# A change to a kernel

A Trainium2 kernel in raw Bass. Each change is traced through the code before it is run; then its result is given, and at the end why.

## The inputs

From the reference program:

~~~python
kernel_name = 'mk_xattn_ffn_d2_seqx_r8_28faa9'
~~~

The reference program's inputs, by name, type and shape:

~~~text
x: float32 [4, 512, 128]
ctx_1024: float32 [4, 77, 128]
mask_BxSxS2_ik0: int32 [4, 512, 77]
L0_xattn_fm_w: float32 [8, 8]
L0_xattn_fm_b: float32 [8]
L0_xattn_fc_w: float32 [128, 256]
L0_xattn_fc_b: float32 [128]
L0_ffn_gate_W: float32 [128, 8]
L0_ffn_W1: float32 [8, 128, 64]
L0_ffn_b1: float32 [8, 64]
L0_ffn_W2: float32 [8, 64, 128]
L0_ffn_b2: float32 [8, 128]
L0_ffn_Ws1: float32 [128, 64]
L0_ffn_bs1: float32 [64]
L0_ffn_Ws2: float32 [64, 128]
L0_ffn_bs2: float32 [128]
L0_ffn_route_scale: float32 []
L1_xattn_Wq: float32 [128, 128]
L1_xattn_bq: float32 [128]
L1_xattn_Wk: float32 [128, 128]
L1_xattn_bk: float32 [128]
L1_xattn_Wv: float32 [128, 128]
L1_xattn_bv: float32 [128]
L1_xattn_Wo: float32 [128, 128]
L1_xattn_bo: float32 [128]
L1_ffn_gate_w: float32 [8, 128]
L1_ffn_gate_up_w: float32 [8, 1024, 128]
L1_ffn_down_w: float32 [8, 128, 512]
~~~

## The kernel

This version passes the check below. Parts that the changes do not touch are left out, as marked.

~~~python
from contextlib import ExitStack
import concourse.bass as bass
from concourse import mybir
F32 = mybir.dt.float32
F32R = mybir.dt.float32r
BF16 = mybir.dt.bfloat16
I32 = mybir.dt.int32
ALU = mybir.AluOpType
ACT = mybir.ActivationFunctionType
AX = mybir.AxisListType
P = 128
NB, SEQ, D = 4, 512, 128
NI = SEQ // P
KEYS = 77
# ... lines 15 to 18 left out
E0, H0 = 8, 64
E1, F1 = 8, 512
WR = 3
NT = NB * NI
CH = 2
ROWS = NT * P
NBLK = CH * NT + E1 - 1
EPS = 1e-5
BIG = 3.0e38
SCALE = float(D) ** -0.5
UNROLL = 4
LOOP0 = 4
LOOP1 = LOOP0 + (NBLK - 1 - LOOP0) // UNROLL * UNROLL
# ... lines 32 to 38 stand in the diff
UNIT_GROUPS = ((0, 3), (3, 4), (4, 6), (6, 8))
def chunks_of_step(m):
    c = m - LAG
# ... lines 42 to 48 stand in the diff
    first = c * P // KEYS
    last = (c * P + chunk_rows(c) - 1) // KEYS
    return first, last + 1
def two_layer_kernel(nc, A, out):
    with ExitStack() as ctx:
        def sem(name):
            return ctx.enter_context(nc.semaphore(name))
        def sb(name, shape, dt=F32, at=ctx):
            return at.enter_context(nc.sbuf_tensor(name, shape, dt))
        ps = ctx.enter_context(nc.psum_tensor("ps", [P, 8, 512], F32))
        bank = [ps[:, i, :] for i in range(8)]
        x = sb("x", [P, NB, NI, D])
        xb = sb("xb", [P, NB, NI, D])
        xn = sb("xn", [P, NB, NI, D])
        xnT = sb("xnT", [P, NB, SEQ])
# ... lines 64 to 66 left out
        ident = sb("ident", [P, P])
# ... lines 68 to 72 left out
        fcT = sb("fcT", [P, 2, D])
        W1 = sb("W1", [P, E0 * H0])
        Ws1 = sb("Ws1", [P, H0])
        gate0 = sb("gate0", [P, E0])
# ... lines 77 to 84 left out
        gate1 = sb("gate1", [P, E1])
# ... lines 86 to 90 left out
        iota8 = sb("iota8", [P, NT, E0])
        sel = sb("sel", [3 * HEADS, 2, NC * P], BF16)
        selG = sb("selG", [3 * E0, 4, P], BF16)
        r_s = sb("r_s", [P, NT, E0])
        r_a = sb("r_a", [P, NT, E0])
        r_b = sb("r_b", [P, NT, E0])
# ... lines 97 to 102 stand in the diff
        wnat = sb("wnat", [P, 4, D], at=l0)
        wT = sb("wT", [P, 3, D], at=l0)
        bqkv = sb("bqkv", [P, 3], at=l0)
# ... lines 106 to 133 left out
        early.close()
        ex = sb("ex", [P, RING, SEQ], at=l0)
        rec = sb("rec", [P, UNITS, HH], at=l0)
# ... lines 137 to 142 stand in the diff
        prT = sb("prT", [KEYS, 2, SEQ])
        srec = sb("srec", [P, 2, NI])
        upn = sb("upn", [P, WR, 8, D])
        dnn = sb("dnn", [P, WR, F1])
        uphi = sb("uphi", [P, E1 * 2 * F1], F32R)
        uplo = sb("uplo", [P, E1 * 2 * F1], F32R)
        dnT = sb("dnT", [P, E1 * F1])
# ... lines 150 to 154 left out
        before = sb("before", [P, E1, E1])
# ... lines 156 to 171 left out
        m_pe = sb("m_pe", [P, CH, NT, E1])
        m_k = sb("m_k", [1, NBLK, E1])
        m_kf = sb("m_kf", [1, NBLK])
        blk_e = sb("blk_e", [1, NBLK], I32)
        m_pack = sb("m_pack", [1, NBLK])
        blk_es = sb("blk_es", [1, NBLK], I32)
        inv = sb("inv", [P, 2, NBLK])
# ... lines 179 to 209 stand in the diff
        ld_x = [load_sem(f"x{b}") for b in range(NB)]
        ld_ctx, ld_fm, ld_w, ld_small, ld_mask = (load_sem(n) for n in ("ctx", "fm", "w", "small", "mask"))
# ... lines 212 to 214 left out
        pool_ident, pool_const, pool_mask, pool_ind, pool_kb = (sem("pool_" + n) for n in ("ident", "const", "mask", "ind", "kb"))
        pool_xb, pool_var, pool_rstd, pool_q = (sem("pool_" + n) for n in ("xb", "var", "rstd", "q"))
# ... lines 217 to 221 left out
        dve_mv, dve_xn, pe_xT, xT_ready = sem("dve_mv"), sem("dve_xn"), sem("pe_xT"), sem("act_xT")
        pe_z, act_qhi, act_q, dve_q = sem("pe_z"), sem("act_qhi"), sem("act_q"), sem("dve_q")
        pe_max, dve_max, dve_nm, pe_nmT, act_nmT = (sem(n) for n in ("pe_max", "dve_max", "dve_nm", "pe_nmT", "act_nmT"))
        pe_sc, act_ex, pe_av, dve_on, pe_onT, act_onT, pe_fc = (
            sem(n) for n in ("pe_sc", "act_ex", "pe_av", "dve_on", "pe_onT", "act_onT", "pe_fc"))
        dve_x = sem("dve_x")
        pe_lg, act_lg, dve_g, pe_gT, dve_gT, pe_G, pe_h, act_h, dve_hg, pe_y = (
            sem(n) for n in ("pe_lg", "act_lg", "dve_g", "pe_gT", "dve_gT", "pe_G", "pe_h", "act_h", "dve_hg", "pe_y"))
        pe_s1, dve_s1, act_s1, pe_pT, act_pT, pe_o1 = (sem(n) for n in ("pe_s1", "dve_s1", "act_s1", "pe_pT", "act_pT", "pe_o1"))
        pe_upT, act_upT, dve_upT = sem("pe_upT"), sem("act_upT"), sem("dve_upT")
# ... lines 232 to 253 left out
        def _(sp):
# ... lines 255 to 267 left out
            sp.dma_start(W1[:, :].rearrange("d (e h) -> d e h", e=E0), A["L0_ffn_W1"].rearrange("e d h -> d e h")).then_inc(ld_small, 16)
            sp.dma_start(Ws1[:, :], A["L0_ffn_Ws1"]).then_inc(ld_small, 16)
            sp.dma_start(gate0[:, :], A["L0_ffn_gate_W"]).then_inc(ld_small, 16)
# ... lines 271 to 275 left out
            for t in range(3):
                sp.dma_start(b2[E0 * t:E0 * t + E0, :], A["L0_ffn_b2"]).then_inc(ld_small, 16)
# ... lines 278 to 280 left out
            sp.wait_ge(pe_fc, NB)
            sp.wait_ge(dve_on, len(UNIT_GROUPS) * NB)
            sp.wait_ge(act_onT, NB * NI)
# ... lines 284 to 289 left out
            for b in range(NB):
                sp.wait_ge(dve_xn, (3 * NB + b + 1) * NI)
                sp.dma_start(xn_dram[b * SEQ:(b + 1) * SEQ, :].rearrange("(i p) d -> p i d", p=P), xn[:, b, :, :]).then_inc(xn_stored, 16)
# ... lines 293 to 305 left out
        def wide(ap, *shape):
            return ap.to_broadcast(list(shape))
        @block.gpsimd
        def _(g):
# ... lines 310 to 355 left out
            for b in range(NB):
                for half in range(2):
                    if b == half == 0:
                        g.wait_ge(dve_kf, 4)
                    g.tensor_tensor(kblo[:, b, half, :].bitcast(F32R).rearrange("p (h k) -> p h k", h=HH),
                                    wide(kflo[:, half, b * KEYS:(b + 1) * KEYS].bitcast(F32).unsqueeze(1), P, HH, KEYS),
                                    wide(maskK[:, :].unsqueeze(2), P, HH, KEYS), ALU.mult).then_inc(pool_kb, 1)
# ... lines 363 to 411 left out
            def scatter(k):
                g.wait_ge(dve_y1, k + 1)
                g.indirect_dma_start(y_dram, bass.IndirectOffsetOnAxis(ap=dst_row[:, k:k + 1], axis=0),
                                     yb[:, k % 2, :], None).then_inc(scattered[k % 2], 16)
# ... lines 416 to 424 left out
        def _(v):
            link = [0]
            def step(ins):
                link[0] += 1
                ins.then_inc(dve_link, 1)
            def settle():
                v.wait_ge(dve_link, link[0])
            def layernorm_stats(b):
                for i in range(NI):
                    step(v.bn_stats(stats[:, b, i, :], x[:, b, i, :]))
                settle()
                for i in range(NI):
                    ins = v.bn_aggr(mv[:, b, i, :], stats[:, b, i, :])
                    if i < NI - 1:
                        step(ins)
                settle()
                ins.then_inc(dve_mv, 1)
            def layernorm_apply(k, b):
                v.wait_ge(pool_rstd, k * NB + b + 1)
# ... lines 444 to 469 stand in the diff
                settle()
                step(v.tensor_tensor(m[:, 0, t], m[:, 0, t], m[:, 5, t], ALU.mult))
                step(v.tensor_tensor(m[:, 2, t], m[:, 2, t], m[:, 5, t], ALU.mult))
                settle()
            v.wait_ge(ld_fm, 16 * N_FM)
            v.tensor_copy(fmrep[:, :, :], wide(fm[:, 0:HD].unsqueeze(1), HD, HEADS, HD)).then_inc(dve_c, 1)
# ... lines 476 to 481 left out
            for half in range(2):
                for s in range(2):
                    v.tensor_tensor(Wz[:, half, :, s, :], wide(fmT[:, 0:HD].unsqueeze(1), P, HH, HD),
                                    wide(mask16[:, s, half * HH:half * HH + HH].unsqueeze(2), P, HH, HD),
                                    ALU.mult).then_inc(dve_Wz, 1)
# ... lines 487 to 498 left out
            for b in range(NB):
                for half in range(2):
                    v.tensor_tensor(kbhi[:, b, half, :].rearrange("p (h k) -> p h k", h=HH),
                                    wide(kfhi[:, half, b * KEYS:(b + 1) * KEYS].bitcast(F32).unsqueeze(1), P, HH, KEYS),
                                    wide(maskK[:, :].unsqueeze(2), P, HH, KEYS), ALU.mult).then_inc(dve_kb, 1)
# ... lines 504 to 511 left out
            def max_of(b, j):
                i, half = divmod(j, 2)
                v.wait_ge(pe_max, b * 2 * NI + j + 1)
                v.tensor_reduce(mx[:, b % 2, i, half * HH:half * HH + HH].rearrange("p (a h) -> p a h", a=2),
                                ps[:, 4:6, 0:HK // 2].rearrange("p a (h k) -> p a h k", h=HH // 2),
                                AX.X, ALU.max).then_inc(dve_max, 1)
            def negate_max(b):
                v.wait_ge(dve_max, (b + 1) * 2 * NI)
# ... lines 520 to 528 left out
                v.tensor_tensor(nm[:, b % 2, :, 2, :], r, nm[:, b % 2, :, 1, :], ALU.subtract).then_inc(dve_nm, 1)
            def normalise(b, groups):
                v.wait_ge(pe_av, NJ * (b + 1))
                if b >= 1:
                    v.wait_ge(pe_onT, NI * b)
                for u0, u1 in groups:
                    av = bank[AV_BANKS[u0 // 3]][:, (u0 % 3) * UNIT:(u0 % 3 + u1 - u0) * UNIT]\
                        .rearrange("p (u h f) -> p u h f", u=u1 - u0, h=HH)
                    step(v.reciprocal(rec[:, u0:u1, :], av[:, :, :, FD]))
                    settle()
                    half, i = divmod(u0, NI)
# ... lines 540 to 547 stand in the diff
                step(v.reciprocal(r_s[:, t, :], r_s[:, t, :]))
# ... lines 549 to 555 stand in the diff
                step(v.tensor_tensor(g3r[:, t, :], r_o1[:, t, :], r_o2[:, t, :], ALU.add))
                settle()
                step(v.tensor_copy(g3[:, t, 0, :], g3r[:, t, :]))
                settle()
                step(v.tensor_tensor(g3r[:, t, :], g3r[:, t, :], g3[:, t, 0, :], ALU.subtract))
                settle()
# ... lines 562 to 567 stand in the diff
            for m in range(STEPS):
                b, j = divmod(m, NJ)
                if b >= 1 and j in (1, 2):
                    normalise(b - 1, UNIT_GROUPS[2 * j - 2:2 * j])
                if b + 1 < NB and j < 2 * NI:
# ... lines 573 to 594 stand in the diff
                        n = 4 * b + c
                        v.wait_ge(act_h, 5 * b + c + 1)
# ... lines 597 to 603 stand in the diff
                    v.tensor_tensor(x[:, b - 1, :, :].rearrange("p i d -> p (i d)"), bank[5 + (b - 1) % 2],
                                    xb[:, b - 1, :, :].rearrange("p i d -> p (i d)"), ALU.add).then_inc(dve_x, 1)
                    v.wait_ge(dve_x, NB + b)
                    layernorm_stats(b - 1)
# ... lines 608 to 614 stand in the diff
                s = sc[:, b % 2]
                step(v.tensor_tensor(s, bank[4 + b % 2][:, 0:NI * KEYS].rearrange("p (i k) -> p i k", i=NI),
                                     maskb[:, b, :].rearrange("p (i k) -> p i k", i=NI), ALU.add))
                settle()
                step(v.tensor_reduce(scm[:, b % 2, :], s, AX.X, ALU.max))
# ... lines 620 to 632 stand in the diff
                settle()
                v.wait_ge(pool_xb, 2 * NB + b + 1)
                for t in range(NI):
                    ins = v.scalar_tensor_tensor(out=x[:, b, t, :], in0=o[:, t // 2, t % 2, 0:D], scalar=srec[:, b % 2, t:t + 1],
                                                 in1=xb[:, b, t, :], op0=ALU.mult, op1=ALU.add)
                    if t < NI - 1:
                        step(ins)
                ins.then_inc(dve_x, 1)
# ... lines 641 to 656 stand in the diff
            step(v.tensor_copy(wgt[:, 0, :], r_m[:, 0, :]))
            step(v.tensor_copy(wgt[:, 1, :], r_m[:, 2, :]))
# ... lines 659 to 713 left out
            q, u, row, t0, t1 = inv[:, 0, :], inv[:, 1, :], row_f[:, 0, :], row_f[:, 1, :], row_f[:, 2, :]
# ... lines 715 to 723 left out
            v.tensor_copy(dst_row[:, :], t1).then_inc(dve_idx, 1)
            def split_xg(k, s):
                v.wait_ge(pe_xg, k + 1)
                v.tensor_copy(xghi[:, s, :], bank[7][:, 0:P]).then_inc(dve_xg, 1)
                v.wait_ge(dve_xg, 2 * k + 1)
                v.tensor_tensor(xglo[:, s, :], bank[7][:, 0:P], xghi[:, s, :].bitcast(F32), ALU.subtract).then_inc(dve_xg, 1)
            def gate_up(k, s, first=False):
# ... lines 731 to 733 left out
                v.tensor_tensor(hh[:, s, :], gl[:, s, :], bank[2 + s], ALU.mult).then_inc(dve_h, 1)
            def copy_y(k, s, first=False):
# ... lines 736 to 738 left out
                v.tensor_copy(yb[:, s, :], bank[6][:, 0:D]).then_inc(dve_y1, 1)
# ... lines 740 to 770 left out
        def _(s):
            def copy_xT(k, b, src):
                s.wait_ge(pe_xT, k * NB + b + 1)
                s.activation(xnT[:, b, :], src, ACT.Copy).then_inc(xT_ready, 1)
            for half in range(2):
                s.wait_ge(pe_kz, half + 1)
                s.wait_ge(dve_fmT, 1)
                s.activation(kf[:, half, :], bank[2 + half][:, 0:NB * KEYS], ACT.Exp, bias=fmT[:, HD:HD + 1]).then_inc(act_kf, 1)
            for b in range(NB):
                copy_xT(0, b, bank[4 + b % 2])
                for half in range(2):
# ... lines 782 to 785 left out
                    s.activation(qhi[:, b, half, :], bank[half], ACT.Exp, bias=fmT[:, HD:HD + 1]).then_inc(act_qhi, 1)
                    s.activation(qf[:, half, :], bank[half], ACT.Exp, bias=fmT[:, HD:HD + 1]).then_inc(act_q, 1)
                if b == 0:
                    s.wait_ge(pe_wT, 2)
                    s.activation(wT[:, :, :].rearrange("p n d -> p (n d)"), bank[2][:, 0:3 * D], ACT.Copy).then_inc(act_wT, 1)
                    s.activation(fcT[:, :, :].rearrange("p n d -> p (n d)"), bank[3][:, 0:2 * D], ACT.Copy).then_inc(act_wT, 1)
                    s.activation(gate1[:, :], bank[3][:, 2 * D:2 * D + E1], ACT.Copy).then_inc(act_wT, 1)
# ... lines 793 to 797 left out
                elif b == 2:
                    s.wait_ge(pe_ak, 2)
                    s.activation(keyA[:, :], bank[2][:, 0:NB * KEYS], ACT.Copy).then_inc(act_ak, 1)
                    s.activation(keyc[:, :], bank[3][0:1, 0:NB * KEYS], ACT.Copy).then_inc(act_ak, 1)
                else:
                    s.wait_ge(pe_ak, 3)
                    s.activation(Vo[:, :, 0:D], bank[2][0:KEYS, :].rearrange("k (b d) -> k b d", b=NB), ACT.Copy).then_inc(act_ak, 1)
            for n in range(2 * NB):
# ... lines 806 to 808 left out
                for c0, c1, bk in ((0, 4, 2 - 2 * (n % 2)), (4, NC, 3 - 2 * (n % 2))):
                    rows = chunk_rows(c1 - 1)
                    s.activation(Vx[0:rows, n, c0:c1, :, 0:FD],
                                 bank[bk][0:rows, 0:(c1 - c0) * P].rearrange("r (c h f) -> r c h f", h=HH, f=FD),
                                 ACT.Copy).then_inc(act_vx, 1)
# ... lines 814 to 822 stand in the diff
                b, j = divmod(m, NJ)
                if b < NB:
                    rows = chunk_rows(j % NC)
                    s.wait_ge(pe_sc, m + 1)
# ... lines 827 to 841 stand in the diff
            for b in range(NB):
                for c in range(5):
                    n = 5 * b + c
                    s.wait_ge(pe_h, n + 1)
                    if c < 4:
# ... lines 847 to 849 left out
                        s.activation(hraw[:, m % 2, :], bank[1 + n % 2], ACT.Gelu, bias=b1[:, c:c + 1]).then_inc(act_h, 1)
                    else:
# ... lines 852 to 865 stand in the diff
                    cols = slice((2 * e + c) * SEQ, (2 * e + c + 1) * SEQ)
# ... lines 867 to 882 stand in the diff
                if not first:
                    s.wait_ge(dve_h, k - 1)
                s.activation(gl[:, s_, :], bank[s_], ACT.Gelu).then_inc(act_gl, 1)
            def copy_hT(k, s_, first=False):
# ... lines 887 to 889 left out
                s.activation(hhT[:, s_, :, :].rearrange("p c t -> p (c t)"), bank[4], ACT.Copy).then_inc(act_hT, 1)
# ... lines 891 to 903 left out
        def _(pe):
            def mm(out_, lhsT, rhs, start=True, stop=True):
                return pe.matmul(out_, lhsT, rhs, start=start, stop=stop, skip_group_check=True)
            def transpose_xn(k, b, dst):
                for i in range(NI):
                    pe.wait_ge(dve_xn, (k * NB + b) * NI + i + 1)
                    ins = pe.transpose(dst[:, i * P:(i + 1) * P], xn[:, b, i, :], ident[:, :])
                ins.then_inc(pe_xT, 1)
# ... lines 912 to 920 left out
            mm(bank[1][:, HD:HD + 1], isgn[:, :, :, :].rearrange("e h s d -> e (h s d)"), fm[:, HD:HD + 1]).then_inc(pe_fm, 1)
            pe.wait_ge(dve_ctxT, 1)
            pe.wait_ge(dve_Wz, 4)
            for half in range(2):
                mm(bank[2 + half][:, 0:NB * KEYS], Wz[:, half].rearrange("p h s d -> p (h s d)"), ctxT[:, :]).then_inc(pe_kz, 1)
            def fold(b):
                if b == 0:
# ... lines 928 to 934 left out
                    pe.transpose(bank[3][:, 2 * D:2 * D + E1], gate1n[:, :], ident[0:E1, 0:E1]).then_inc(pe_wT, 1)
                elif b == 1:
                    pe.wait_ge(act_wT, 3)
                    for n in range(2):
                        mm(bank[2 + n][:, 0:NB * KEYS], wT[:, n, :], ctxT[:, :]).then_inc(pe_kv, 1)
                elif b == 2:
                    pe.wait_ge(act_kv, 2)
                    mm(bank[2][:, 0:NB * KEYS], wnat[:, 0, :], KT[:, :]).then_inc(pe_ak, 1)
                    mm(bank[3][0:1, 0:NB * KEYS], bqkv[:, 0:1], KT[:, :]).then_inc(pe_ak, 1)
# ... lines 944 to 948 left out
            for b in range(NB):
                if b >= 2:
                    pe.wait_ge(xT_ready, b - 1)
                transpose_xn(0, b, bank[4 + b % 2])
                pe.wait_ge(xT_ready, b + 1)
                for half in range(2):
# ... lines 955 to 957 left out
                    mm(bank[half], Wz[:, half].rearrange("p h s d -> p (h s d)"), xnT[:, b, :]).then_inc(pe_z, 1)
# ... lines 959 to 965 left out
            def max_job(b, j):
                i, half = divmod(j, 2)
                n = b * 2 * NI + j
                if n >= 1:
                    pe.wait_ge(dve_max, n)
# ... lines 971 to 974 left out
            def turn_nm(b):
                pe.wait_ge(dve_nm, b + 1)
                if b >= 2:
                    pe.wait_ge(dve_x, b - 1)
# ... lines 979 to 982 left out
            def score_job(m):
# ... lines 984 to 986 left out
                cols = slice(c * P, c * P + rows)
                o = bank[1 + m % 2][0:rows, :]
                if j == 0:
                    pe.wait_ge(act_nmT, b + 1)
                if m >= 2:
                    pe.wait_ge(act_ex, m - 1)
                mm(o, sel[:, half, cols], nmT[:, b % 2, :], True, False)
# ... lines 994 to 1007 stand in the diff
                rows = chunk_rows(c)
                h0, h1 = chunk_heads(c)
                pe.wait_ge(act_ex, n + 1)
                for i in range(NI):
                    u = half * NI + i
                    if c == 0 and u in (0, 3, 6) and b >= 1:
                        pe.wait_ge(dve_on, len(UNIT_GROUPS) * (b - 1) + {0: 1, 3: 3, 6: 4}[u])
# ... lines 1015 to 1039 left out
            for m in range(STEPS):
                b, j = divmod(m, NJ)
                for n in chunks_of_step(m):
                    value_job(n)
                if b < NB:
# ... lines 1045 to 1089 stand in the diff
                        n = 5 * b + c
                        if n >= 2:
                            pe.wait_ge(act_h, n - 1)
                        if c < 4:
                            mm(bank[1 + n % 2], W1[:, c * P:(c + 1) * P], xnT[:, b, :]).then_inc(pe_h, 1)
                            m = 4 * b + c
                            if c == 0:
                                pe.wait_ge(dve_gT, b + 1)
                            if m >= 2:
                                pe.wait_ge(dve_hg, m - 1)
# ... lines 1100 to 1109 stand in the diff
                    pe.wait_ge(act_h, 5 * b)
                    if p >= 2:
                        pe.wait_ge(dve_x, NB + p - 1)
                    for i in range(NI):
                        o = bank[5 + p % 2][:, i * D:(i + 1) * D]
                        tok = slice(i * P, (i + 1) * P)
                        for c in range(4):
                            mm(o, hg[:, p % 2, c, tok], W2[:, c, :], c == 0, False)
                        mm(o, hs[:, p % 2, tok], Ws2[:, :], False, False)
# ... lines 1119 to 1128 stand in the diff
                for i in range(NI):
                    o = bank[4 + b % 2][:, i * KEYS:(i + 1) * KEYS]
                    mm(o, xnT[:, b, i * P:(i + 1) * P], keyA[:, b * KEYS:(b + 1) * KEYS], True, False)
                    ins = mm(o, ones_row[:, :], keyc[:, b * KEYS:(b + 1) * KEYS], False, True)
                ins.then_inc(pe_s1, 1)
# ... lines 1134 to 1139 stand in the diff
                            pe.wait_ge(act_upT, 3 * e)
                        else:
                            pe.wait_ge(dve_upT, 2 * (e - 1) + c + 1)
                    for j in range(4):
# ... lines 1144 to 1169 stand in the diff
                for t in range(NI):
                    pair, i = divmod(t, 2)
# ... lines 1172 to 1179 stand in the diff
            pe.wait_ge(dve_cnt, 1)
            rank = bank[6][:, 0:(NT + 1) * E1]
            mm(rank, lower[:, :], cnt[:, :, :].rearrange("p t e -> p (t e)"), True, False)
            for t in range(NT):
                left = NT - t
                ins = mm(rank[:, (t + 1) * E1:].rearrange("p (t e) -> p t e", e=E1), onesb[:, :],
# ... lines 1186 to 1192 stand in the diff
            ins.then_inc(pe_inv, 1)
            def turn_xg(k, s, first=False):
                pe.wait_ge(gathered[s], 8 * k - 8 * s + 16)
                if not first:
                    pe.wait_ge(dve_xg, 2 * k)
                pe.transpose(bank[7][:, 0:P], xg[:, s, :], ident[:, :]).then_inc(pe_xg, 1)
            def expert(k):
                return pe.value_load(blk_e[0:1, bass.ds(k, 1)], min_val=0, max_val=E1 - 1)
            def up(k, s, e, first=False):
# ... lines 1202 to 1204 left out
                for a in range(2):
                    o = bank[2 * a + s]
                    cols = bass.ds(e * (2 * F1) + a * F1, F1)
# ... lines 1208 to 1230 left out
            pe.wait_ge(dve_upT, 2 * E1)
# ... lines 1232 to 1249 left out
            last = NBLK - 1
# ... lines 1251 to 1278 left out
~~~

## The check

Each version is built for the chip and then run in the instruction-level simulator with its race detector on. The run must end, and the outputs must be finite and agree with the reference within bounds. A version can fail by a data race, a semaphore race, a deadlock, NaN or inf, wrong values, a read of memory that it has not written, or a refusal by the build. The simulator fills memory that was never written with NaN and refuses most reads of bytes that still belong to an earlier tile. The race detector takes semaphore waits and drains, with what follows from them, as order. Queue order serves between TensorE's matmuls and transposes, except in the row-tile case below; on another engine it does not order a compute instruction's write after an earlier compute instruction's read, whatever the distance. It also counts as data races, when nothing orders them, two engines on one PSUM bank and 32-partition quadrant, reads included; two matmuls from different row tiles of one tiling mode into one bank and quadrant; and two Pool instructions in which different Q7 cores both read or both write the same 16 partitions, the cores being counted from each operand's start partition. A wait on an engine's compute instruction covers its earlier compute instructions. Most reads of SBUF or PSUM bytes last written under another tensor's name are refused, padding included.

## Change 1, to the kernel above

~~~diff
--- before.py
+++ after.py
@@ -32,7 +32,7 @@
 NJ = 2 * NC
 LAG = 2
 RING = 5
-STEPS = NB * NJ + 7
+STEPS = NB * NJ + LAG
 UNITS = 2 * NI
 UNIT = HH * (FD + 1)
 AV_BANKS = (3, 6, 7)
@@ -42,7 +42,7 @@
     if not 0 < c < NB * NJ or c % NJ == 0:
         return []
     return [c - 1, c] if c % NJ == 1 else [c]
-EARLY = NB - 1
+EARLY = 2
 def chunk_rows(c):
     return min(P, HK - c * P)
 def chunk_heads(c):
@@ -97,6 +97,8 @@
         r_o1 = sb("r_o1", [P, NT, E0])
         r_o2 = sb("r_o2", [P, NT, E0])
         r_m = sb("r_m", [P, 6, NT])
+        g3 = sb("g3", [P, NT, 3, E0], BF16)
+        g3r = sb("g3r", [P, NT, E0])
         l0 = ExitStack()
         ctx_tok = sb("ctx_tok", [KEYS, NB, D], at=l0)
         ctxT = sb("ctxT", [P, NB * KEYS], at=l0)
@@ -137,6 +139,25 @@
         on = sb("on", [P, NI, HEADS * FD], at=l0)
         onT = sb("onT", [P, NI, 2, P], at=l0)
         l0.close()
+        mlp = ExitStack()
+        hraw = sb("hraw", [P, 2, SEQ], at=mlp)
+        hg = sb("hg", [P, 2, 4, SEQ], at=mlp)
+        hs = sb("hs", [H0, 2, SEQ], at=mlp)
+        gT3 = sb("gT3", [3 * E0, NB, SEQ], BF16, at=mlp)
+        mlp.close()
+        slots = ExitStack()
+        r_hot = sb("r_hot", [P, CH * NT, P], BF16, at=slots)
+        b_hot = sb("b_hot", [P, CH * NT, NBLK], BF16, at=slots)
+        b_val = sb("b_val", [P, CH * NT, 2, NBLK], BF16, at=slots)
+        slots.close()
+        yc = sb("yc", [P, 2, CH, NI, D])
+        gl = sb("gl", [P, 2, F1])
+        hh = sb("hh", [P, 2, F1])
+        hhT = sb("hhT", [P, 2, 4, P])
+        xg = sb("xg", [P, 2, D])
+        xghi = sb("xghi", [P, 2, P], F32R)
+        xglo = sb("xglo", [P, 2, P], F32R)
+        yb = sb("yb", [P, 2, D])
         sc = sb("sc", [P, 2, NI, KEYS])
         scm = sb("scm", [P, 2, NI])
         pr = sb("pr", [P, NB, NI, KEYS])
@@ -179,31 +200,9 @@
         row_f = sb("row_f", [P, 3, NBLK])
         src_row = sb("src_row", [P, NBLK], I32)
         dst_row = sb("dst_row", [P, NBLK], I32)
-        mlp = ExitStack()
-        hraw = sb("hraw", [P, 2, SEQ], at=mlp)
-        hg = sb("hg", [P, 2, 4, SEQ], at=mlp)
-        hs = sb("hs", [H0, 2, SEQ], at=mlp)
-        g3 = sb("g3", [P, NT, 3, E0], BF16, at=mlp)
-        g3r = sb("g3r", [P, NT, E0], at=mlp)
-        gT3 = sb("gT3", [3 * E0, NB, SEQ], BF16, at=mlp)
-        mlp.close()
-        slots = ExitStack()
-        r_hot = sb("r_hot", [P, CH * NT, P], BF16, at=slots)
-        b_hot = sb("b_hot", [P, CH * NT, NBLK], BF16, at=slots)
-        b_val = sb("b_val", [P, CH * NT, 2, NBLK], BF16, at=slots)
-        slots.close()
-        yc = sb("yc", [P, 2, CH, NI, D])
-        gl = sb("gl", [P, 2, F1])
-        hh = sb("hh", [P, 2, F1])
-        hhT = sb("hhT", [P, 2, 4, P])
-        xg = sb("xg", [P, 2, D])
-        xghi = sb("xghi", [P, 2, P], F32R)
-        xglo = sb("xglo", [P, 2, P], F32R)
-        yb = sb("yb", [P, 2, D])
         xn_dram = nc.dram_tensor("xn_dram", (ROWS, D), F32, kind="Internal").ap()
         y_dram = nc.dram_tensor("y_dram", (CH * ROWS + NBLK * P, D), F32, kind="Internal").ap()
         UPT = (2, 3, 0)
-        XT1 = (1, 2, 4, 7)
         n_ld = [0]
         def load_sem(name):
             return sem("ld_" + name)
@@ -444,26 +443,28 @@
                 for i in range(NI):
                     v.tensor_scalar(xn[:, b, i, :], x[:, b, i, :], mv[:, b, i, 0:1], rstd[:, b, i:i + 1],
                                     ALU.subtract, ALU.mult).then_inc(dve_xn, 1)
-            def route(t0=0, t1=NT):
-                m, n, t = r_m, t1 - t0, slice(t0, t1)
+            def first_best(t0, t1, src, best, onehot_):
+                t, n = slice(t0, t1), t1 - t0
                 def w(i):
-                    return wide(m[:, i, t].unsqueeze(2), P, n, E0)
-                def first_best(src, best, onehot_):
-                    step(v.tensor_reduce(m[:, best, t], src[:, t, :], AX.X, ALU.max))
-                    settle()
-                    step(v.tensor_tensor(r_b[:, t, :], src[:, t, :], w(best), ALU.is_equal))
-                    settle()
-                    step(v.tensor_tensor(r_b[:, t, :], r_b[:, t, :], iota8[:, t, :], ALU.mult))
-                    settle()
-                    step(v.tensor_reduce(m[:, best + 1, t], r_b[:, t, :], AX.X, ALU.max))
-                    settle()
-                    step(v.tensor_tensor(onehot_[:, t, :], r_b[:, t, :], w(best + 1), ALU.is_equal))
-                    settle()
-                first_best(r_s, 0, r_o1)
+                    return wide(r_m[:, i, t].unsqueeze(2), P, n, E0)
+                step(v.tensor_reduce(r_m[:, best, t], src[:, t, :], AX.X, ALU.max))
+                settle()
+                step(v.tensor_tensor(r_b[:, t, :], src[:, t, :], w(best), ALU.is_equal))
+                settle()
+                step(v.tensor_tensor(r_b[:, t, :], r_b[:, t, :], iota8[:, t, :], ALU.mult))
+                settle()
+                step(v.tensor_reduce(r_m[:, best + 1, t], r_b[:, t, :], AX.X, ALU.max))
+                settle()
+                step(v.tensor_tensor(onehot_[:, t, :], r_b[:, t, :], w(best + 1), ALU.is_equal))
+                settle()
+            def second_best(t0, t1):
+                t = slice(t0, t1)
                 step(v.scalar_tensor_tensor(out=r_a[:, t, :], in0=r_o1[:, t, :], scalar=-BIG, in1=r_s[:, t, :],
                                             op0=ALU.mult, op1=ALU.add))
                 settle()
-                first_best(r_a, 2, r_o2)
+                first_best(t0, t1, r_a, 2, r_o2)
+            def best_weights(t0, t1):
+                m, t = r_m, slice(t0, t1)
                 step(v.tensor_tensor(m[:, 4, t], m[:, 0, t], m[:, 2, t], ALU.add))
                 settle()
                 step(v.reciprocal(m[:, 5, t], m[:, 4, t]))
@@ -540,8 +541,8 @@
                     v.tensor_tensor(on[:, i:i + u1 - u0, half * HH * FD:(half + 1) * HH * FD].rearrange("p u (h f) -> p u h f", h=HH),
                                     av[:, :, :, 0:FD], wide(rec[:, u0:u1, :].unsqueeze(3), P, u1 - u0, HH, FD),
                                     ALU.mult).then_inc(dve_on, 1)
-            def gates(part, t0, t1):
-                t, n = slice(t0, t1), t1 - t0
+            def gate_scores(part, t0, t1):
+                t = slice(t0, t1)
                 v.wait_ge(act_lg, part + 1)
                 step(v.tensor_scalar(r_s[:, t, :], r_s[:, t, :], 1.0, None, ALU.add))
                 settle()
@@ -549,7 +550,8 @@
                 settle()
                 step(v.tensor_scalar(r_s[:, t, :], r_s[:, t, :], route_scale[:, 0:1], None, ALU.mult))
                 settle()
-                route(t0, t1)
+            def gate_parts(t0, t1):
+                t, n = slice(t0, t1), t1 - t0
                 step(v.tensor_tensor(r_o1[:, t, :], r_o1[:, t, :], wide(r_m[:, 0, t].unsqueeze(2), P, n, E0), ALU.mult))
                 step(v.tensor_tensor(r_o2[:, t, :], r_o2[:, t, :], wide(r_m[:, 2, t].unsqueeze(2), P, n, E0), ALU.mult))
                 settle()
@@ -562,6 +564,13 @@
                 step(v.tensor_copy(g3[:, t, 1, :], g3r[:, t, :]))
                 settle()
                 v.tensor_tensor(g3[:, t, 2, :], g3r[:, t, :], g3[:, t, 1, :], ALU.subtract).then_inc(dve_g, 1)
+            def attention_out(b):
+                v.wait_ge(pe_fc, b + 1)
+                v.wait_ge(pool_xb, b + 1)
+                v.tensor_tensor(x[:, b, :, :].rearrange("p i d -> p (i d)"), bank[0],
+                                xb[:, b, :, :].rearrange("p i d -> p (i d)"), ALU.add).then_inc(dve_x, 1)
+                v.wait_ge(dve_x, b + 1)
+                layernorm_stats(b)
             for j in range(2 * NI):
                 max_of(0, j)
             negate_max(0)
@@ -573,22 +582,29 @@
                     max_of(b + 1, j)
                 if b + 1 < NB and j == 2 * NI - 1:
                     negate_max(b + 1)
-                if b == NB and j == 3:
-                    gates(0, 0, EARLY * NI)
+                if b >= 2:
+                    tiles = ((b - 2) * NI, (b - 1) * NI)
+                    if j == 3 and b < NB:
+                        gate_scores(b - 2, *tiles)
+                    if j == 4 and b < NB:
+                        first_best(*tiles, r_s, 0, r_o1)
+                    if j == 5 and b < NB:
+                        second_best(*tiles)
+                    if j == 8 and b < NB:
+                        best_weights(*tiles)
+                    if j == 9 and b < NB:
+                        gate_parts(*tiles)
                 if b >= 1 and j == 6:
-                    v.wait_ge(pe_fc, b)
-                    v.wait_ge(pool_xb, b)
-                    v.tensor_tensor(x[:, b - 1, :, :].rearrange("p i d -> p (i d)"), bank[0],
-                                    xb[:, b - 1, :, :].rearrange("p i d -> p (i d)"), ALU.add).then_inc(dve_x, 1)
-                    v.wait_ge(dve_x, b)
-                    layernorm_stats(b - 1)
+                    attention_out(b - 1)
                 if b >= 1 and j == 8:
                     layernorm_apply(1, b - 1)
-            layernorm_apply(1, NB - 1)
+            normalise(NB - 1, UNIT_GROUPS[2:])
             for b in range(NB + 1):
+                if b == 1:
+                    layernorm_apply(1, NB - 1)
                 if b < NB:
                     v.wait_ge(pe_gT, b + 1)
-                    v.tensor_copy(gT3[:, b, :], bank[0].bitcast(BF16)[0:3 * E0, 0:SEQ]).then_inc(dve_gT, 1)
+                    v.tensor_copy(gT3[:, b, :], bank[7].bitcast(BF16)[0:3 * E0, 0:SEQ]).then_inc(dve_gT, 1)
                     if b >= 2:
                         v.wait_ge(pe_y, b - 1)
                     for c in range(4):
@@ -597,7 +613,14 @@
                         v.wait_ge(pe_G, n + 1)
                         v.tensor_tensor(hg[:, b % 2, c, :], hraw[:, n % 2, :], bank[3 + n % 2], ALU.mult).then_inc(dve_hg, 1)
                     if b == 0:
-                        gates(1, EARLY * NI, NT)
+                        attention_out(NB - 1)
+                    if b == 1:
+                        tiles = (EARLY * NI, NT)
+                        gate_scores(EARLY, *tiles)
+                        first_best(*tiles, r_s, 0, r_o1)
+                        second_best(*tiles)
+                        best_weights(*tiles)
+                        gate_parts(*tiles)
                 if b >= 1:
                     v.wait_ge(pe_y, b)
                     v.wait_ge(pool_xb, NB + b)
@@ -608,7 +631,7 @@
                 if b >= 2:
                     layernorm_apply(2, b - 2)
             layernorm_apply(2, NB - 1)
-            for b in range(NB):
+            def softmax_shift(b):
                 v.wait_ge(pe_s1, b + 1)
                 if b >= 2:
                     v.wait_ge(act_s1, b - 1)
@@ -620,13 +643,13 @@
                 settle()
                 v.scalar_tensor_tensor(out=s, in0=wide(scm[:, b % 2, :].unsqueeze(2), P, NI, KEYS), scalar=-BIG / 2,
                                        in1=s, op0=ALU.max, op1=ALU.subtract).then_inc(dve_s1, 1)
-            for b in range(NB):
-                for e in (2 * b, 2 * b + 1):
-                    for c in range(2):
-                        n = 2 * e + c
-                        cols = slice(n * SEQ, (n + 1) * SEQ)
-                        v.wait_ge(act_upT, 3 * e + c + 1)
-                        v.tensor_tensor(uplo[:, cols], bank[UPT[c]], uphi[:, cols].bitcast(F32), ALU.subtract).then_inc(dve_upT, 1)
+            def low_weights(e):
+                for c in range(2):
+                    n = 2 * e + c
+                    cols = slice(n * SEQ, (n + 1) * SEQ)
+                    v.wait_ge(act_upT, 3 * e + c + 1)
+                    v.tensor_tensor(uplo[:, cols], bank[UPT[c]], uphi[:, cols].bitcast(F32), ALU.subtract).then_inc(dve_upT, 1)
+            def attention1_out(b):
                 v.wait_ge(pe_o1, b + 1)
                 o = ps[:, 6:8, 0:2 * (D + 1)].rearrange("p a (i d) -> p a i d", i=2)
                 step(v.reciprocal(srec[:, b % 2, :].rearrange("p (a i) -> p a i", a=2), o[:, :, :, D]))
@@ -641,16 +664,28 @@
                 settle()
                 v.wait_ge(dve_x, 2 * NB + b + 1)
                 layernorm_stats(b)
+            for b in range(NB):
+                softmax_shift(b)
+                if b < 2:
+                    low_weights(b)
+            for b in range(NB):
+                if b < NB - 1:
+                    low_weights(2 * b + 2)
                 if b >= 1:
                     layernorm_apply(3, b - 1)
+                attention1_out(b)
+                if b < NB - 1:
+                    low_weights(2 * b + 3)
             layernorm_apply(3, NB - 1)
-            v.wait_ge(pe_lg, 3)
+            v.wait_ge(pe_lg, EARLY + 2)
             lg = bank[4][:, 0:NT * E1].rearrange("p (i e) -> p i e", i=NT)
             step(v.tensor_reduce(r_m[:, 0, :], lg, AX.X, ALU.max))
             settle()
             v.tensor_tensor(r_a[:, :, :], lg, wide(r_m[:, 0, :].unsqueeze(2), P, NT, E1), ALU.subtract).then_inc(dve_g, 1)
-            v.wait_ge(act_lg, 3)
-            route()
+            v.wait_ge(act_lg, EARLY + 2)
+            first_best(0, NT, r_s, 0, r_o1)
+            second_best(0, NT)
+            best_weights(0, NT)
             v.tensor_tensor(cnt[:, 0:NT, :], r_o1[:, :, :], r_o2[:, :, :], ALU.add).then_inc(dve_cnt, 1)
             step(v.tensor_copy(onehot[:, 0, :, :], r_o1[:, :, :]))
             step(v.tensor_copy(onehot[:, 1, :, :], r_o2[:, :, :]))
@@ -814,9 +849,13 @@
             def copy_nmT(b):
                 s.wait_ge(pe_nmT, b + 1)
                 s.activation(nmT[:, b % 2, :], bank[0].bitcast(BF16)[0:3 * HEADS, 0:SEQ], ACT.Copy).then_inc(act_nmT, 1)
+            def copy_onT(b, pair):
+                s.wait_ge(pe_onT, b * NI + 2 * pair + 2)
+                s.activation(onT[:, 2 * pair:2 * pair + 2, :, :].rearrange("p i a t -> p (i a t)"),
+                             bank[0], ACT.Copy).then_inc(act_onT, 2)
             def gate_exp(part, t0, t1):
                 s.wait_ge(pe_lg, part + 1)
-                s.activation(r_s[:, t0:t1, :], bank[7][:, t0 * E0:t1 * E0].rearrange("p (i e) -> p i e", i=t1 - t0),
+                s.activation(r_s[:, t0:t1, :], bank[0][:, t0 * E0:t1 * E0].rearrange("p (i e) -> p i e", i=t1 - t0),
                              ACT.Exp, scale=-1.0).then_inc(act_lg, 1)
             copy_nmT(0)
             for m in range(STEPS):
@@ -827,15 +866,12 @@
                     if m >= RING:
                         s.wait_ge(pe_av, m - RING + 1)
                     s.activation(ex[0:rows, m % RING, :], bank[1 + m % 2][0:rows, :], ACT.Exp, scale=SCALE).then_inc(act_ex, 1)
-                if b == NB and j == 2:
-                    for e in range(EARLY):
-                        copy_xT(1, e, bank[XT1[e]])
-                    gate_exp(0, 0, EARLY * NI)
-                if b >= 1 and j in (3, 4):
-                    pair = j - 3
-                    s.wait_ge(pe_onT, (b - 1) * NI + 2 * pair + 2)
-                    s.activation(onT[:, 2 * pair:2 * pair + 2, :, :].rearrange("p i a t -> p (i a t)"),
-                                 bank[0], ACT.Copy).then_inc(act_onT, 2)
+                if 2 <= b < NB and j == 0:
+                    copy_xT(1, b - 2, bank[0])
+                if 2 <= b < NB and j == 2:
+                    gate_exp(b - 2, (b - 2) * NI, (b - 1) * NI)
+                if 1 <= b < NB and j in (3, 4):
+                    copy_onT(b - 1, j - 3)
                 if b + 1 < NB and j == NJ - 1:
                     copy_nmT(b + 1)
             s.wait_ge(ld_small, 16 * N_SMALL)
@@ -852,14 +888,14 @@
                         if b >= 2:
                             s.wait_ge(pe_y, b - 1)
                         s.activation(hs[:, b % 2, :], bank[1 + n % 2][0:H0, :], ACT.Gelu, bias=bs1[:, 0:1]).then_inc(act_h, 1)
-                if b == 0:
-                    copy_xT(1, NB - 1, bank[XT1[NB - 1]])
-                    gate_exp(1, EARLY * NI, NT)
+                    if b == 0 and c in (1, 2):
+                        copy_onT(NB - 1, c - 1)
+                    if b == 1 and c in (0, 1):
+                        copy_xT(1, EARLY + c, bank[0])
+                    if b == 1 and c == 2:
+                        gate_exp(EARLY, EARLY * NI, NT)
             for b in range(NB):
                 copy_xT(2, b, bank[b])
-            for b in range(NB):
-                s.wait_ge(dve_s1, b + 1)
-                s.activation(pr[:, b], sc[:, b % 2], ACT.Exp, scale=-SCALE).then_inc(act_s1, 1)
             def copy_weights(e):
                 for c in range(3):
                     s.wait_ge(pe_upT, 3 * e + c + 1)
@@ -867,16 +903,23 @@
                     dst = uphi[:, cols] if c < 2 else dnT[:, e * F1:(e + 1) * F1]
                     s.activation(dst, bank[UPT[c]], ACT.Copy).then_inc(act_upT, 1)
             for b in range(NB):
-                copy_weights(2 * b)
+                s.wait_ge(dve_s1, b + 1)
+                s.activation(pr[:, b], sc[:, b % 2], ACT.Exp, scale=-SCALE).then_inc(act_s1, 1)
+                if b < 2:
+                    copy_weights(b)
+            for b in range(NB):
                 s.wait_ge(pe_pT, b + 1)
                 if b >= 2:
                     s.wait_ge(pe_o1, b - 1)
                 s.activation(prT[:, b % 2, :], bank[1][0:KEYS, :], ACT.Copy).then_inc(act_pT, 1)
-                copy_weights(2 * b + 1)
+                if b < NB - 1:
+                    copy_weights(2 * b + 2)
                 if b >= 1:
                     copy_xT(3, b - 1, bank[5])
+                if b < NB - 1:
+                    copy_weights(2 * b + 3)
             copy_xT(3, NB - 1, bank[5])
-            s.wait_ge(dve_g, 3)
+            s.wait_ge(dve_g, EARLY + 2)
             s.activation(r_s[:, :, :], r_a[:, :, :], ACT.Exp).then_inc(act_lg, 1)
             def gelu(k, s_, first=False):
                 s.wait_ge(pe_up, k + 1)
@@ -994,14 +1037,35 @@
                 mm(o, kbhi[:, b, half, cols], qhi[:, b, half, :], False, False)
                 mm(o, kblo[:, b, half, cols], qhi[:, b, half, :], False, False)
                 mm(o, kbhi[:, b, half, cols], qlo[:, b, half, :], False, True).then_inc(pe_sc, 1)
-            def gate_logits(b):
+            def gate_logits(b, last):
                 pe.wait_ge(ld_small, 16 * N_SMALL)
                 pe.wait_ge(xT_ready, NB + b + 1)
                 for i in range(NI):
                     at = (b * NI + i) * E0
-                    ins = mm(bank[7][:, at:at + E0], xnT[:, b, i * P:(i + 1) * P], gate0[:, :])
-                if b in (EARLY - 1, NB - 1):
+                    ins = mm(bank[0][:, at:at + E0], xnT[:, b, i * P:(i + 1) * P], gate0[:, :])
+                if last:
                     ins.then_inc(pe_lg, 1)
+            def turn_on(b, pair):
+                pe.wait_ge(dve_on, len(UNIT_GROUPS) * (b + 1))
+                if pair == 1:
+                    pe.wait_ge(act_onT, b * NI + 2)
+                elif 1 <= b < NB - 1:
+                    pe.wait_ge(act_lg, b)
+                else:
+                    pe.wait_ge(act_nmT, min(b + 2, NB))
+                    if b >= 1:
+                        pe.wait_ge(dve_x, b)
+                for i in range(2):
+                    for a in range(2):
+                        at = (2 * i + a) * P
+                        ins = pe.transpose(bank[0][:, at:at + P], on[:, 2 * pair + i, a * P:(a + 1) * P], ident[:, :])
+                ins.then_inc(pe_onT, 2)
+            def project(b):
+                pe.wait_ge(act_onT, (b + 1) * NI)
+                for i in range(NI):
+                    for a in range(2):
+                        ins = mm(bank[0][:, i * D:(i + 1) * D], onT[:, i, a, :], fcT[:, a, :], a == 0, a == 1)
+                ins.then_inc(pe_fc, 1)
             def value_job(n):
                 b, j = divmod(n, NJ)
                 half, c = divmod(j, NC)
@@ -1045,45 +1109,28 @@
                     score_job(m)
                 if b + 1 < NB and j < 2 * NI:
                     max_job(b + 1, j)
-                if b == NB and j == 2:
-                    pe.wait_ge(act_ex, NB * NJ)
-                    pe.wait_ge(dve_max, NB * 2 * NI)
-                    for e in range(EARLY):
-                        transpose_xn(1, e, bank[XT1[e]])
-                    pe.wait_ge(dve_on, len(UNIT_GROUPS) * NB)
-                    for e in range(EARLY):
-                        gate_logits(e)
-                if b >= 1 and j in (3, 4):
-                    pe.wait_ge(dve_on, len(UNIT_GROUPS) * b)
-                    if j == 3:
-                        pe.wait_ge(act_nmT, min(b + 1, NB))
-                        if b >= 2:
-                            pe.wait_ge(dve_x, b - 1)
-                    else:
-                        pe.wait_ge(act_onT, (b - 1) * NI + 2)
-                    for i in range(2):
-                        for a in range(2):
-                            at = (2 * i + a) * P
-                            ins = pe.transpose(bank[0][:, at:at + P], on[:, 2 * (j - 3) + i, a * P:(a + 1) * P], ident[:, :])
-                    ins.then_inc(pe_onT, 2)
-                if b >= 1 and j == 5:
-                    pe.wait_ge(act_onT, b * NI)
-                    for i in range(NI):
-                        for a in range(2):
-                            ins = mm(bank[0][:, i * D:(i + 1) * D], onT[:, i, a, :], fcT[:, a, :], a == 0, a == 1)
-                    ins.then_inc(pe_fc, 1)
+                if 2 <= b < NB and j == 0:
+                    pe.wait_ge(act_nmT, b + 1)
+                    transpose_xn(1, b - 2, bank[0])
+                if 2 <= b < NB and j == 2:
+                    gate_logits(b - 2, True)
+                if 1 <= b < NB and j in (3, 4):
+                    turn_on(b - 1, j - 3)
+                if 1 <= b < NB and j == 5:
+                    project(b - 1)
                 if b + 1 < NB and j == NJ - 1:
                     turn_nm(b + 1)
             pe.wait_ge(pool_mask, 3)
             for b in range(NB + 1):
                 if b < NB:
-                    pe.wait_ge(dve_g, 1 if b < EARLY else 2)
+                    pe.wait_ge(dve_g, min(b, EARLY) + 1)
                     if b == 0:
-                        pe.wait_ge(dve_x, NB)
+                        pe.wait_ge(dve_on, len(UNIT_GROUPS) * NB)
+                        pe.wait_ge(act_ex, NB * NJ)
                     else:
                         pe.wait_ge(dve_gT, b)
                     for i in range(NI):
-                        ins = pe.transpose(bank[0].bitcast(BF16)[0:3 * E0, i * P:(i + 1) * P],
+                        ins = pe.transpose(bank[7].bitcast(BF16)[0:3 * E0, i * P:(i + 1) * P],
                                            g3[:, b * NI + i].rearrange("p a e -> p (a e)"), identb[:, :])
                     ins.then_inc(pe_gT, 1)
                     for c in range(5):
@@ -1100,10 +1147,18 @@
                             mm(bank[3 + m % 2], selG[:, c, :], gT3[:, b, :]).then_inc(pe_G, 1)
                         else:
                             mm(bank[1 + n % 2][0:H0, :], Ws1[:, :], xnT[:, b, :]).then_inc(pe_h, 1)
-                if b == 0:
-                    pe.wait_ge(act_lg, 1)
-                    transpose_xn(1, NB - 1, bank[XT1[NB - 1]])
-                    gate_logits(NB - 1)
+                        if b == 0 and c in (1, 2):
+                            turn_on(NB - 1, c - 1)
+                        if b == 0 and c == 3:
+                            project(NB - 1)
+                        if b == 1 and c in (0, 1):
+                            pe.wait_ge(dve_x, NB)
+                            pe.wait_ge(xT_ready, NB + EARLY + c)
+                            transpose_xn(1, EARLY + c, bank[0])
+                        if b == 1 and c == 2:
+                            pe.wait_ge(xT_ready, 2 * NB)
+                            for e in range(EARLY, NB):
+                                gate_logits(e, e == NB - 1)
                 if b >= 1:
                     p = b - 1
                     pe.wait_ge(dve_hg, 4 * b)
@@ -1119,10 +1174,7 @@
                         for t in range(3):
                             ins = mm(o, gT3[:, p, tok], b2s[:, t, :], False, t == 2)
                     ins.then_inc(pe_y, 1)
-            pe.wait_ge(dve_x, 2 * NB)
-            for b in range(NB):
-                transpose_xn(2, b, bank[b])
-            for b in range(NB):
+            def scores1(b):
                 pe.wait_ge(xT_ready, 2 * NB + b + 1)
                 if b >= 2:
                     pe.wait_ge(dve_s1, b - 1)
@@ -1134,6 +1186,8 @@
             def turn_weights(e):
                 pe.wait_ge(ld_up[e], 16)
                 pe.wait_ge(ld_dn[e], 16)
+                if e == 0:
+                    pe.wait_ge(xT_ready, 3 * NB)
                 for c in range(3):
                     if e >= 1:
                         if c == 2:
@@ -1144,26 +1198,14 @@
                         src = upn[:, e % WR, 4 * c + j, :] if c < 2 else dnn[:, e % WR, j * P:(j + 1) * P]
                         ins = pe.transpose(bank[UPT[c]][:, j * P:(j + 1) * P], src, ident[:, :])
                     ins.then_inc(pe_upT, 1)
-            def expert_logits(b):
-                if b >= 1:
-                    pe.wait_ge(xT_ready, 3 * NB + b)
-                transpose_xn(3, b, bank[5])
-                pe.wait_ge(xT_ready, 3 * NB + b + 1)
-                for i in range(NI):
-                    at = (b * NI + i) * E1
-                    ins = mm(bank[4][:, at:at + E1], xnT[:, b, i * P:(i + 1) * P], gate1[:, :])
-                if b == NB - 1:
-                    ins.then_inc(pe_lg, 1)
-            pe.wait_ge(dve_s1, NB)
-            for b in range(NB):
-                turn_weights(2 * b)
+            def turn_probs(b):
                 pe.wait_ge(act_s1, b + 1)
                 if b >= 1:
                     pe.wait_ge(act_pT, b)
                 for i in range(NI):
                     ins = pe.transpose(bank[1][0:KEYS, i * P:(i + 1) * P], pr[:, b, i, :], ident[:, :])
                 ins.then_inc(pe_pT, 1)
-                turn_weights(2 * b + 1)
+            def values1(b):
                 pe.wait_ge(act_pT, b + 1)
                 if b >= 1:
                     pe.wait_ge(dve_x, 2 * NB + b)
@@ -1172,8 +1214,37 @@
                     ins = mm(bank[6 + pair][:, i * (D + 1):(i + 1) * (D + 1)],
                              prT[:, b % 2, t * P:(t + 1) * P], Vo[:, b, :])
                 ins.then_inc(pe_o1, 1)
+            def turn_xn3(b):
+                if b >= 1:
+                    pe.wait_ge(xT_ready, 3 * NB + b)
+                transpose_xn(3, b, bank[5])
+            def expert_logits(b):
+                pe.wait_ge(xT_ready, 3 * NB + b + 1)
+                for i in range(NI):
+                    at = (b * NI + i) * E1
+                    ins = mm(bank[4][:, at:at + E1], xnT[:, b, i * P:(i + 1) * P], gate1[:, :])
+                if b == NB - 1:
+                    ins.then_inc(pe_lg, 1)
+            pe.wait_ge(dve_x, 2 * NB)
+            for b in range(NB):
+                transpose_xn(2, b, bank[b])
+            for b in range(NB):
+                scores1(b)
+                if b < 2:
+                    turn_weights(b)
+            pe.wait_ge(dve_s1, NB)
+            for b in range(NB):
+                turn_probs(b)
+                if b < NB - 1:
+                    turn_weights(2 * b + 2)
+                values1(b)
+                if b >= 1:
+                    turn_xn3(b - 1)
+                if b < NB - 1:
+                    turn_weights(2 * b + 3)
                 if b >= 1:
                     expert_logits(b - 1)
+            turn_xn3(NB - 1)
             expert_logits(NB - 1)
             pe.wait_ge(dve_x, 3 * NB)
             pe.wait_ge(pool_mask, 4)
@@ -1186,7 +1257,7 @@
                          wide(cnt[:, t:t + 1, :], P, left, E1), False, t == NT - 1)
             ins.then_inc(pe_rank, 1)
             pe.wait_ge(dve_hot, 1)
-            pe.wait_ge(act_lg, 3)
+            pe.wait_ge(act_lg, EARLY + 2)
             for n in range(CH * NT):
                 ins = mm(bank[7][:, 0:2 * NBLK], r_hot[:, n, :], b_val[:, n, :, :].rearrange("p a k -> p (a k)"),
                          n == 0, n == CH * NT - 1)
~~~

### Trace

1. Hunks in order.
 - STEPS becomes NB*NJ+LAG; EARLY becomes 2 (was 3).
 - g3 and g3r move into the lasting stack.
 - mlp, slots and yc..yb move from the top of SBUF to just after `l0.close()`. XT1 is removed.
 - route/gates split into first_best, second_best, best_weights, gate_scores, gate_parts; attention_out(b) added.
 - DVE step loop: gates for b-2 at j=3,4,5,8,9. MLP loop: gT3 now from bank 7; attention_out(3) at b=0; last gates at b=1.
 - DVE layer 1: softmax_shift, low_weights and attention1_out regrouped; final waits become EARLY+2.
 - ACT: copy_onT, with xT and logit copies through bank 0; weight copies move earlier.
 - PE: turn_on, project and gate_logits on bank 0; layer 1 reordered.

2. Sizes. From `HEADS * FD` filling two 128 blocks, three UNITs per bank and `(4, NC)`, the fit is HH=8, FD=16, HK=616, NC=5, NJ=10, so STEPS=42. Does a value job get lost? m=40 gives c=38, m=41 gives c=39, the last. DVE at m=41 runs groups 0 and 1 after `pe_av` 40; `normalise(NB - 1, UNIT_GROUPS[2:])` adds the other two, so dve_on reaches 16. Nothing is lost.

3. SBUF. From l0's base: hraw 0-4096, hg to 20480, hs to 24576, gT3 to 28672. On the same base, yc..yb take 8192+3*4096+4*1024=24576, then sc to 27040, scm to 27072, pr to 32000, prT to 36096, srec to 36128, upn from 36128. The total shrinks: the old top 29952 is replaced by 24576 below plus 1280 lasting.

4. Do mlp tensors trample live l0 bytes? At MLP b=0, `on` and `onT` are still live. They follow ctx_tok, ctxT, wnat, wT, ex (10240), rec and lines 106 to 133. Those hidden lines evidently hold the q, kb and Vx operands, which are far more than the missing few KiB; exact offsets are left out. Every first mlp write follows a PE increment: gT3 after `pe_gT`, hraw and hs after `pe_h`, hg after act_h and pe_G. These cover all score and value reads.

5. Does sc or pr overwrite live gT3? DVE writes sc after `pe_s1`, which PE issues after the last y matmul reading gT3; pr follows dve_s1. Do the upn loads hit anything in MLP? upn begins above 28672, and SP waits pe_fc 4, dve_on 16 and act_onT 16, which cover on, onT, ex and rec. g3 is written during attention, and it is now outside l0.

6. Bank 0 in the steps, b=2. PE waits act_nmT 3, transposes xn(1,0) (dve_xn from DVE step (1,8)), and ACT copies it at j=0. gate_logits(0) waits xT_ready 5 and raises pe_lg to 1. ACT reads columns 0..31, act_lg 1. turn_on(1,0) waits `act_lg` >= 1; pair 1 waits act_onT 6; project waits 8; attention_out(1) reads on pe_fc 2. turn_nm(3) waits dve_x 2. b=3 repeats with act_lg 2. For turn_on(0) the bound is act_nmT 2. The bank has one owner at each moment.

7. MLP b=0. PE waits dve_g 1, dve_on 16, act_ex 40, then writes bank 7; its av reader is closed by dve_on. turn_on(3,0) at c=1 waits act_nmT 4 and dve_x 3; pair 1 waits act_onT 14, from ACT c=1; project at c=3 waits 16, from ACT c=2. DVE attention_out(3) comes after four hg products, none of which need it. h uses banks 1 and 2, G uses 3 and 4, y uses 5 and 6, so bank 0 is free of open groups.

8. MLP b=1. DVE first applies LN(1,3), pool_rstd 8. PE waits dve_x 4 and xT_ready 6, transposes xn(1,2); at c=1 xT_ready 7; at c=2 xT_ready 8, then logits for tiles 8..15, columns 64..127. ACT raises act_lg to 3; DVE does gates after its hg loop, dve_g 3. Could DVE and PE block each other? ACT c=2 needs dve_hg 5, already issued by then; PE y(0) needs dve_hg 4. PE b=2 needs dve_g 3, which DVE gives before its pe_y wait. No cycle. gT reuse of bank 7 waits `dve_gT` b.

9. DVE chains. Each split function ends in settle, except the g3[2] write, and g3r's later tiles are disjoint. r_m, r_b and r_a therefore have ordered reuse. Totals: pe_lg, act_lg and dve_g all give 3, then 4 = EARLY+2. apply(2,b) rewrites xn after pe_y, past transpose(1,b).

10. Are inputs ready for the earlier gates? ld_small is waited on by PE before pe_lg, and its loads come before SP's pe_fc wait. iota8's and route_scale's ordering with DVE rests partly on omitted lines.

11. Layer 1 banks. Bank 0's last reader is under act_lg 3, inside dve_g 3; banks 1 to 3 are under act_h 20 and dve_hg 16. turn_weights(0) waits xT_ready 12 before banks 2, 3 and 0. turn_weights(1) waits dve_upT 1, 2 and act_upT 3; DVE low_weights(0) follows softmax_shift(0), whose PE and ACT needs come earlier. softmax_shift(1) needs scores1(1), which follows turn_weights(0). PE waits dve_s1 4 before turn_xn3 touches bank 5.

12. Layer 1 loop. b=0: weights(2) needs dve_upT 3 (low(1)); values1(0); weights(3) needs 5, from low(2), before attention1_out(0). b=1: weights(4) needs 7, from low(3); values1(1) needs dve_x 9; turn_xn3(0) needs apply(3,0), after low(4), which needs act_upT 14, after pT(1); ACT copies xT(3,0), then weights(5). b=3: no weights; xn3(2), logits(2), then xn3(3) and logits(3). Experts run 0..7 once on all three engines, pe_upT 24, dve_upT 16. Queue order agrees everywhere.

13. Weighing. No printed access is left open. The riskiest new access is ACT's hraw and DVE's gT3 over l0's bytes while the last attention output is still in flight; the `pe_h` and `pe_gT` waits close the PE readers, and the placement of on and onT above 28672 closes the rest, though it rests partly on omitted allocations. Omitted Pool lines are a small residual risk. The forecast is a pass.

Verdict before the run: it passes the check (chance of passing: 84 in 100).

### Result

The version passed the check.

## Why change 1 passed

A near version failed with a data race:

~~~text
PsumBankConflict: PSUM bank conflict (core 0): Activation READ(ps) and the earlier PE WRITE(ps) both use PSUM bank 0, partitions 0-31, and nothing orders them: the earlier instruction is PE instruction #651 and engine Activation is only synchronized with PE instructions through #645.
Prior Instruction I-3155 :  PE Matmult out=[dt.float32@ps_set+88:[[4096, 128], [1, 8]]] in=[dt.float32@gate0_set:[[8, 128], [1, 8]], dt.float32@xnT_set+1408:[[2048, 128], [1, 128]]] start_tensor_calc=True stop_tensor_calc=True tile_size=(128, 128) tile_position=(0, 0) 
[cut]
~~~

From that version to this one:

~~~diff
--- before.py
+++ after.py
@@ -1157,4 +1157,5 @@
                             transpose_xn(1, EARLY + c, bank[0])
                         if b == 1 and c == 2:
+                            pe.wait_ge(xT_ready, 2 * NB)
                             for e in range(EARLY, NB):
                                 gate_logits(e, e == NB - 1)
~~~

The easiest break is the reuse of bank 0 in MLP pass b = 1. At c = 1 PE transposes xn(1,3) into bank 0, and ACT empties it with `copy_xT(1, EARLY + c, bank[0])`, which brings xT_ready to 8. At c = 2 PE writes logits into the same bank. `gate_logits(2, False)` itself waits only for NB + 2 + 1 = 7, the copy of xn(1,2). The added `pe.wait_ge(xT_ready, 2 * NB)` asks for 8, so ACT's last copy has finished before the first logit matmul.

The near version lacks only that wait. Its message names a matmul at +88, which is (2 * 4 + 3) * 8: the last tile of `gate_logits(2)`. ACT is synchronized through #645, likely the last transpose of xn(1,3). The c = 2 h and G matmuls and four logit matmuls then give #651. The ACT read is likely `copy_xT(1, 3, bank[0])`, since the message cuts off its operands.

The rule comes from the stated check and the message: two engines may not use one bank and quadrant unordered. The Trainium skill's PSUM page reports that such overlaps raise an error and can return wrong data, so the near fault could harm a chip run; that was not run.

The trace in hindsight. The forecast was right. Step 8 decided it with "at c=2 xT_ready 8, then logits", but it did not say that `gate_logits(2)` alone would accept 7 while ACT still reads bank 0. Step 13 ranked the SBUF overlay as riskiest instead. Step 4 rests on left-out allocations ("evidently hold"), as does the placement of on and onT in step 13; step 8's need for dve_hg 5 and step 10 also rest on left-out lines. The pass settles the doubts about overlay and ordering for the simulator only.

To carry over. When several transposes and then matmuls share one PSUM bank, check that the first matmul waits for the other engine's copy of the last transpose, since a helper's own wait may cover only an earlier block.
